# A change to a kernel

A Trainium2 kernel in raw Bass. Each change is traced through the code before it is run; then its result is given, and at the end why.

## The inputs

From the reference program:

~~~python
kernel_name = 'mk_adaln_d1_jaxref_r4_f7cf9a'
~~~

The reference program's inputs, by name, type and shape:

~~~text
L0_attn_x: float32 [4, 1024, 512]
L0_attn_ln1_g: float32 [512]
L0_attn_ln1_b: float32 [512]
L0_attn_ln2_g: float32 [512]
L0_attn_ln2_b: float32 [512]
L0_attn_tm_w: float32 [512]
L0_attn_tm_u: float32 [512]
L0_attn_tm_mu_r: float32 [512]
L0_attn_tm_mu_k: float32 [512]
L0_attn_tm_mu_v: float32 [512]
L0_attn_tm_Wr: float32 [512, 512]
L0_attn_tm_Wk: float32 [512, 512]
L0_attn_tm_Wv: float32 [512, 512]
L0_attn_tm_Wout: float32 [512, 512]
L0_attn_cm_mu_r: float32 [512]
L0_attn_cm_mu_k: float32 [512]
L0_attn_cm_Wr: float32 [512, 512]
L0_attn_cm_Wk: float32 [512, 512]
L0_attn_cm_Wv: float32 [512, 512]
L0_ffn_Wr: float32 [8, 512]
L0_ffn_Wg: float32 [8, 352, 512]
L0_ffn_Wu: float32 [8, 352, 512]
L0_ffn_Wd: float32 [8, 512, 352]
L0_ffn_Wsg: float32 [704, 512]
L0_ffn_Wsu: float32 [704, 512]
L0_ffn_Wsd: float32 [512, 704]
L0_c: float32 [4, 512]
L0_wmod: float32 [512, 3072]
~~~

## The kernel

This version passes the check below. Parts that the changes do not touch are left out, as marked.

~~~python
import math
from contextlib import ExitStack
import concourse.bass as bass
from concourse import mybir
ALU = mybir.AluOpType
ACT = mybir.ActivationFunctionType
AX = mybir.AxisListType
F32 = mybir.dt.float32
F32R = mybir.dt.float32r
I32 = mybir.dt.int32
P = 128
D = 512
# ... lines 13 to 15 left out
NT = N // P
TPB = T // P
EPS = 1e-5
E = 8
# ... lines 20 to 23 left out
R = 2 * P
# ... lines 25 to 27 left out
NJ = NPAIR + NSINGLE
FU = 15
SPLIT = 19
LAG = 4
STEPS = 2 * FU + LAG
# ... lines 33 to 37 left out
GROUPS = [(0, 8), (8, 8), (16, 8), (24, 4), (28, 4)]
GT = max(size for _, size in GROUPS)
assert all(n0 + size == n1 for (n0, size), (n1, _) in zip(GROUPS, GROUPS[1:] + [(NT, 0)]))
# ... lines 41 to 47 left out
    def done(self, n, name):
        return self.sem, n * len(self.at) + self.at[name]
# ... lines 50 to 52 left out
    def done(self, n, name):
        return self.sem_of[name], n + 1
class Tile:
    def __init__(self, pair, offset, count, first=0):
        self.pair, self.offset, self.count, self.first = pair, offset, count, first
        self.p = offset % 2
        self.n = offset if pair is None else 2 * pair + offset
        self.half = offset // 2 if pair is None else pair + offset // 2
    def back(self, d):
        return Tile(self.pair, self.offset - d, self.count, self.first)
    def real(self):
        return self.pair is not None or self.first <= self.offset < self.count
    def pairs_since(self, first):
        return Tile(self.pair, self.offset - first, NT // 2)
    def only(self, n):
        return self.pair is None and self.n == n
# ... lines 69 to 74 left out
assert sum(is_single(j) for j in range(NJ)) == NSINGLE and not is_single(NJ - 1)
EARLY0 = 2 * FU
ROUTED0 = 2 * SPLIT
LATE0 = ROUTED0 + NU
UNITS = 2 * NT + NU
class Unit:
    def __init__(self, u):
        self.u = u
        self.slot = u % 2
        self.routed = ROUTED0 <= u < LATE0
        self.early, self.late = u < ROUTED0, u >= LATE0
        if self.routed:
            k = u - ROUTED0
# ... lines 88 to 101 left out
    def first_late(self):
        return self.late and self.n == SPLIT
def slot_of(n):
    return (n - FU) % 2 if n < SPLIT else n % 2
def loads_of(n):
    if n < SPLIT:
        return (n - FU) // 2 + 1
    return len([m for m in range(FU, SPLIT) if slot_of(m) == slot_of(n)]) + (n - SPLIT) // 2 + 1
UNIT = {u: Unit(u) for u in range(EARLY0, UNITS)}
def units_of(j):
    if j < 0:
        return [ROUTED0 + j]
    if j < NJ:
        return [u for u in range(ROUTED0, LATE0) if UNIT[u].load == j]
# ... lines 116 to 118 left out
def split_places():
    hi_first, hi_middle, lo_before, lo_after = ({u: [] for u in UNIT} for _ in range(4))
    hi_first[ROUTED0 - 1].append((0, "gu"))
    lo_before[ROUTED0 - 1].append((0, "gu"))
    for j in range(NJ + 2):
# ... lines 124 to 131 left out
        elif alone:
# ... lines 133 to 144 left out
assert pieces_in_turn(HI_FIRST, HI_MIDDLE) == pieces_in_turn(LO_BEFORE, LO_AFTER)
# ... lines 146 to 148 left out
assert combined_at(NT // 2 - 1)[0] < NT
# ... lines 150 to 167 left out
    done = -lead
# ... lines 169 to 172 left out
        done = max(done, CHANNEL_UP_TO[n])
    for s in range(done, STEPS + 1):
        channel_step(Tile(None, s, NT))
def in_fused(v):
    return v.real() and v.n < 2 * FU
def group_of(n):
    return next(g for g, (n0, size) in enumerate(GROUPS) if n0 <= n < n0 + size)
def group_at(step, wait):
    for g, (n0, size) in enumerate(GROUPS):
# ... lines 182 to 187 left out
assert SCATTERED == list(range(24))
# ... lines 189 to 196 left out
def build(nc, io, out):
# ... lines 198 to 210 left out
    with ctx:
# ... lines 212 to 217 left out
        def flat(ap):
            return ap.rearrange("p a b -> p (a b)")
# ... lines 220 to 227 left out
        row_of_tile = tables.put("row_of_tile", [P, NJ], I32)
# ... lines 229 to 233 left out
        assert tables.at <= consts.at
# ... lines 235 to 240 left out
        shift = {name: after_vecs.put("shift_" + name, [P, 1, E]) for name in ("pair", "single")}
        single_from = after_vecs.put("single_from", [P, 1, E])
        assert after_vecs.at <= consts.at
# ... lines 244 to 293 left out
        assert first.at <= nc.sbuf_usable_end
        mod_rows = [ring[0:B, p, :] for ring in (h_t, hh, hin_t) for p in range(2)]
        gate_sign, gate_neg = xh[0:B, :], flat(diff1[0:B, :, :])
        second = Shelf(nc, w1_at)
# ... lines 298 to 316 left out
        second.at = max(second.at, w1_at + 8 * 4 * C * D + 4 * (2 * D + D + 8 * D))
# ... lines 318 to 338 left out
        assert second.at <= route_at
        routing = Shelf(nc, route_at)
        slots = routing.put("slots", [P, 2, NT], I32)
        w1 = routing.put("w1", [P, NT, 1])
        w2 = routing.put("w2", [P, NT, 1])
        route = {name: routing.put("route_" + name, [P, GT, E]) for name in ("iota", "ex", "sc", "oh1", "oh2")}
        slot_f = Shelf(nc, routing.at - 2 * 4 * GT * E).put("slot_f", [P, 2 * NT, 1])
        out_slots = Shelf(nc, routing.at - 4 * GT * E).put("out_slots", [P, 2, NT], I32)
        assert GT * E == 2 * NT
# ... lines 348 to 351 left out
        region = routing.put("region", [P, 1, E])
# ... lines 353 to 355 left out
        assert routing.at <= kept_at
# ... lines 357 to 361 left out
        assert made.at <= sc_at + 4 * 2 * D
# ... lines 363 to 372 left out
        assert third.at <= w1_at
# ... lines 374 to 376 left out
        assert fourth.at <= route_at
        temp = Shelf(nc, w2_at + 4 * RAW)
        count = {name: temp.put("count_" + name, [P, 1, E]) for name in ("total", "padded", "even", "paired", "single", "pair_end", "single_end")}
# ... lines 380 to 388 left out
        row_f = temp.put("row_f", [P, NJ, 1])
        assert temp.at <= w2_at + 4 * (2 * RAW - D)
# ... lines 391 to 474 left out
        tk_pe = steps("tk_pe", "turned", "cv")
# ... lines 476 to 492 left out
        pads_zero = sem("pads_zero")
        dn_pad = sem("dn_pad")
        raw_pad = sem("raw_pad")
        hid_pad = sem("hid_pad")
        route_vec = sem("route_vec")
        route_exp = sem("route_exp")
        route_pe = sem("route_pe")
        route_done = sem("route_done")
# ... lines 501 to 527 left out
            return [ap[:, c, :] for c in range(n)]
        def turn(pe, bank, rows):
            for c in range(C):
                last = pe.transpose(bank[:, c * P:(c + 1) * P], rows[:, c * P:(c + 1) * P], ident[:])
            return last
        def bank_chunks(bank):
            return bank[:].rearrange("p (c t) -> p c t", c=C)
        PS_R, PS_K, PS_T1, PS_O, PS_TR = psum[0:5]
        PS_V = psum[5:7]
        PS_R2, PS_T23, PS_K2, PS_TK = psum[0], psum[2], psum[4], psum[6]
        PS_CV = PS_K2
        PS_LG = psum[3][:, F:F + 16]
        PS_RANK = psum[3][:, F + 16:F + 16 + (GT + 1) * E].rearrange("p (t e) -> p t e", e=E)
        def mod_t_ready(t):
            batch = t.n // TPB
            return mod_t_in[batch % 2], 16 * (batch // 2) + 16
        def wait_h_rows(eng):
            for p in range(2):
                eng.wait_ge(h_out[p], 16 * (NT // 2))
        MOD_AT = [1, 2, 7, 8, 9, 14]
        MOD_DONE = MOD_AT[-1]
# ... lines 549 to 554 stand in the diff
        def load_raw_gu(sp, i, gu_rows):
            sp.dma_start(raw[i][:, 0:C * GU], gu_rows).then_inc(raw_gu_in[i], 16)
        def load_raw_dn(sp, i, dn_rows):
            whole = FK - 1
            sp.dma_start(raw[i][:, C * GU:C * GU + whole * D].rearrange("p (k d) -> p k d", k=whole),
                         dn_rows[0:whole * P, :].rearrange("(k p) d -> p k d", p=P)).then_inc(raw_dn_in[i], 16)
            sp.dma_start(raw[i][0:F - whole * P, C * GU + whole * D:RAW],
                         dn_rows[whole * P:F, :]).then_inc(raw_dn_in[i], 16)
        def wait_a2(eng):
            eng.wait_ge(*lg_vec.done(NT - 1, "copied"))
            for p in range(2):
                eng.wait_ge(xres_out[p], 16 * (NT // 2))
                eng.wait_ge(h3_out[p], 16 * (NT // 2))
        def wait_routed(eng):
            for p in range(2):
                eng.wait_ge(ys_out[p], 16 * len(range(p, NU, 2)))
        PS_X, PS_G, PS_U, PS_H, PS_RT, PS_Y = psum[0], psum[1:3], psum[3:5], psum[5], psum[6], psum[7]
        block = ctx.enter_context(nc.Block())
        @block.sync
        def _(sp):
            names = ["ln1_g", "ln1_b", "ln2_g", "ln2_b", "mu_r", "mu_k", "mu_v", "mu_r2", "mu_k2"]
# ... lines 576 to 600 left out
            for b in range(B):
                sp.dma_start(flat(mod1[:, b]), mod_d[b, 0:2 * D].partition_broadcast(P)).then_inc(mod1_in, 16)
# ... lines 603 to 615 left out
            def load_x(t):
                if t.pair is None and t.n < 3:
                    return
                row = sp.snap(t.n * P) if t.pair is not None else t.n * P
# ... lines 620 to 622 left out
            def store_h(t):
                row = sp.snap(t.n * P) if t.pair is not None else t.n * P
# ... lines 625 to 631 left out
            def load_hin(t):
                row = sp.snap(t.n * P) if t.pair is not None else t.n * P
# ... lines 634 to 637 left out
            def store_x2(t):
                row = sp.snap(t.n * P) if t.pair is not None else t.n * P
                sp.wait_ge(*x2_vec.done(t.n, "x2"))
                sp.dma_start(x2_d[bass.ds(row, P), :], hin_t[:, t.p, :]).then_inc(x2_out[t.p], 16)
            def load_x2(t):
                row = sp.snap(t.n * P) if t.pair is not None else t.n * P
# ... lines 644 to 655 left out
            def load_shared_gu(i):
                sp.dma_start(flat(gu_in[i][:]), io["sh_gu"][i]).then_inc(sw_in[i], 16)
# ... lines 658 to 665 left out
            def load_shared(t):
                if t.pair is None and t.n == 0:
                    for i in range(2):
                        load_shared_gu(i)
                if t.pair is None and t.n == 1:
# ... lines 671 to 674 left out
                if t.pair is None and t.n == 2 * TPB + LAG + 1:
                    sp.wait_ge(*base_vec.done(TPB - 1, "gated"))
                    load_gb(1)
            def later_x2(t):
                if t.pair is not None or t.n >= 2:
# ... lines 680 to 715 left out
            def store_rs(v):
                if not 0 < v.n < 2 * FU or v.p:
# ... lines 718 to 720 left out
                sp.wait_ge(*base_vec.done(tile, "base"))
                sp.dma_start(xres_d[row:row + P, :], rs_t[:]).then_inc(rs_out, 16)
            def load_scattered(n):
                if n == 0:
                    sp.wait_ge(route_ones, 2)
                    sp.wait_ge(route_const, 4)
                if n >= 2:
                    sp.wait_ge(sc_out[n % 2], 32 * (n // 2))
                sp.wait_ge(h3_out[n % 2], 16 * (n // 2) + 16)
                sp.dma_start(sc_rows[:, n % 2, :], h3_d[n * P:(n + 1) * P, :]).then_inc(sc_in[n % 2], 16)
            def load_next_scattered(t):
                for n in scattered_at(t.n + 1):
                    load_scattered(n)
            lead, _, channel_step = in_turn((load_mod, 0), (load_x2r, 0), (load_xr, 0), (load_shared, 0), (load_rs, LAG),
                                            (store_xres, 1), (store_h3, 1), (later_x2, -4), (store_rs, LAG))
            def channel_step_and_rows(t):
                if t.only(0):
                    sp.wait_ge(*rkv_pe.done(NT - 1, "v"))
                    sp.wait_ge(zero_out, 16 * (SPARE // P))
                channel_step(t)
                load_next_scattered(t)
# ... lines 742 to 753 stand in the diff
                order = n - FU
                if order >= 2:
                    sp.wait_ge(sr_in[order % 2], 16 * (order // 2))
                sp.dma_start(base[:, n, :], xres_d[n * P:(n + 1) * P, :]).then_inc(sr_in[order % 2], 16)
            expert_of = {}
            def load_gu(j):
                if j >= 2:
                    sp.wait_ge(*rw_lo_vec.done(j - 2, "gu_lo"))
                if j >= NJ:
                    load_raw_gu(sp, j % 2, io["sh_gu"][j - NJ])
                    return
                column = table_column(j)
                expert_of[j] = sp.value_load(eid[0:1, column:column + 1], min_val=0, max_val=E - 1)
                load_raw_gu(sp, j % 2, io["ex_gu"][bass.ds(expert_of[j], 1)].rearrange("a p c -> (a p) c"))
            def load_dn(j):
                if j >= 2:
                    sp.wait_ge(*rw_lo_vec.done(j - 2, "dn_lo"))
                if j >= NJ:
                    load_raw_dn(sp, j % 2, io["sh_dn"][j - NJ])
                else:
                    load_raw_dn(sp, j % 2, io["ex_dn"][bass.ds(expert_of[j], 1)].rearrange("a f d -> (a f) d"))
# ... lines 775 to 795 stand in the diff
                j, half = UNIT[ROUTED0 + k].load, UNIT[ROUTED0 + k].half
                column = table_column(j)
                first = sp.value_load(row_of_tile[0:1, column:column + 1], min_val=0,
                                      max_val=XS_ROWS - (P if is_single(j) else R))
                if k >= 2:
                    sp.wait_ge(*x_pe.done(k - 2, "turned"))
                sp.dma_start(ex_x[:, k % 2, :], xs_d[bass.ds(first + half * P, P), :]).then_inc(ex_in[k % 2], 16)
            sp.wait_ge(h3T_out, 16 * NT)
            sp.wait_ge(pad_out, 16 * E)
            for p in range(2):
                sp.wait_ge(sc_out[p], 32 * 13)
            sp.wait_ge(sc_last_out, 32 * (NT - 26))
            for k in range(3):
                load_rows(k)
            sp.wait_ge(rs_out, 16 * FU)
            def load_base(n):
                if n >= 2:
                    sp.wait_ge(fb_in[n % 2], 16 * (n // 2))
                sp.dma_start(base[:, n, :], xres_d[n * P:(n + 1) * P, :]).then_inc(fb_in[n % 2], 16)
            def routed_step(unit):
                if unit.k + 3 < NU:
                    load_rows(unit.k + 3)
                if unit.begins and unit.load < FU:
                    load_base(unit.load)
                elif unit.begins and SPLIT <= unit.load < NT:
                    load_residual(unit.load)
# ... lines 822 to 826 left out
            for u in range(ROUTED0, LATE0):
# ... lines 828 to 839 left out
        def _(pool):
# ... lines 841 to 894 left out
            def scatter(n):
                pool.wait_ge(route_vec, (group_of(n) + 1) * ROUTE_OPS)
                pool.wait_ge(sc_in[n % 2], 16 * (n // 2) + 16)
                for k in range(2):
                    pool.indirect_dma_start(xs_d, bass.IndirectOffsetOnAxis(ap=slots[:, k, n:n + 1], axis=0),
# ... lines 900 to 903 left out
            def route_consts(t):
# ... lines 905 to 912 left out
                pool.tensor_copy(region[:, 0, :], region_i[:]).then_inc(route_const, 1)
# ... lines 914 to 927 left out
            pool.memset(y_rows[:, 0, :], 0.0).then_inc(pads_zero, 1)
# ... lines 929 to 934 left out
            def scatter_last(n):
                pool.wait_ge(route_vec, (group_of(n) + 1) * ROUTE_OPS)
                pool.wait_ge(sc_last_in[n // 30], 64 if n < 30 else 32)
                for k in range(2):
                    pool.indirect_dma_start(xs_d, bass.IndirectOffsetOnAxis(ap=slots[:, k, n:n + 1], axis=0),
# ... lines 940 to 947 left out
            for pair in range(NT // 2):
                for k, (rows, arrived) in enumerate(((cb_y1, y1_in), (cb_y2, y2_in))):
                    if pair >= 2:
                        pool.wait_ge(*(cb_vec.done(pair - 2, "both") if k else cb_act.done(pair - 2, "first")))
                    for a in range(2):
                        n = 2 * pair + a
                        pool.indirect_dma_start(rows[:, pair % 2, a, :], None, ys_d,
                                                bass.IndirectOffsetOnAxis(ap=out_slots[:, k, n:n + 1], axis=0)
                                                ).then_inc(arrived[pair % 2], 16)
        @block.scalar
        def _(act):
            act.wait_ge(c_in, 16)
            act.activation(cT[:], cT[:], ACT.Silu).then_inc(silu_c, 1)
            for i, w in enumerate(ORDER):
# ... lines 962 to 964 left out
                act.activation(flat(hi[w][:]), staged[i], ACT.Copy).then_inc(wsplit_hi, 1)
# ... lines 966 to 989 left out
            def rwhi(t):
# ... lines 991 to 993 left out
                act.activation(flat(rw_hi[:]), PS_TR[:], ACT.Copy).then_inc(rw_act.sem, 1)
# ... lines 995 to 1015 left out
            def k2_of(t):
                if t.back(1).real():
                    act.wait_ge(*tk_pe.done(t.back(1).n, "turned"))
# ... lines 1019 to 1022 left out
            def k2hi(t):
                if t.back(1).real():
                    act.wait_ge(*tk_pe.done(t.back(1).n, "cv"))
                act.wait_ge(*tk_pe.done(t.n, "turned"))
                act.activation(flat(k2_hi[:]), PS_TK[:], ACT.Copy).then_inc(tk_act.sem, 1)
            def h3hi(t):
# ... lines 1029 to 1032 left out
                act.activation(flat(h3_hl[:, 0]), PS_T23[:], ACT.Copy).then_inc(t3_act.sem, 1)
# ... lines 1034 to 1038 left out
            def shared_hi(t):
                if t.pair is None and 1 <= t.n <= 2:
                    i = t.n - 1
                    act.wait_ge(sw_in[i], 16)
                    act.activation(flat(gu_hi[i][:]), flat(gu_in[i][:]), ACT.Copy).then_inc(sh_split_hi, 1)
                if t.pair is None and 3 <= t.n <= 4:
# ... lines 1045 to 1047 left out
                    act.activation(flat(dn_hi[i][:]), flat(dn_in[i][:]), ACT.Copy).then_inc(sh_split_hi, 1)
            def hidhi(u, follows=True):
# ... lines 1050 to 1052 left out
                act.activation(flat(hid_hi[:]), PS_H[:, 0:FK * P], ACT.Copy).then_inc(u_act.sem, 1)
# ... lines 1054 to 1065 left out
            def first_turned(t):
                if t.pair is None and t.n == LAG - 1:
# ... lines 1068 to 1072 left out
            def silu_of(v):
# ... lines 1074 to 1078 left out
                if v.n == 2 * FU - 1:
                    load_turned(FU + 1)
                else:
                    fused_turned(v.half + 1)
                if v.n == 2 * FU - 3:
                    act.wait_ge(*xh2_vec.done(NT - 1, "xhat"))
                    load_turned(FU)
# ... lines 1086 to 1090 left out
            def route_exp_of(g):
                if g is not None:
                    ex = route["ex"][:, 0:GROUPS[g][1], :]
                    act.wait_ge(route_vec, g * ROUTE_OPS + ROUTE_LESS_MAX)
                    act.activation(ex, ex, ACT.Exp).then_inc(route_exp, 1)
# ... lines 1096 to 1104 left out
            def routed_x_hi(k):
                if k >= 2:
                    act.wait_ge(*u_pe.done(ROUTED0 + k - 2, "up"))
                else:
                    act.wait_ge(*u_pe.done(max(u for u in UNIT if UNIT[u].early and UNIT[u].x_slot == k), "up"))
                act.wait_ge(*x_pe.done(k, "turned"))
                act.activation(flat(ex_x_hi[k % 2]), PS_X[:], ACT.Copy).then_inc(x_act.sem, 1)
            def expert_hi(j, part):
                if part == "gu":
                    act.wait_ge(*u_pe.done(LAST_OF[j - 2], "up"))
                    act.wait_ge(raw_gu_in[j % 2], 16 * (j // 2) + 16)
                    act.activation(flat(gu_hi[j % 2][:]), raw[j % 2][:, 0:C * GU], ACT.Copy).then_inc(rw_hi_act.sem, 1)
                else:
                    act.wait_ge(*u_pe.done(LAST_OF[j - 2], "down"))
                    act.wait_ge(raw_dn_in[j % 2], 32 * (j // 2) + 32)
                    act.activation(flat(dn_hi[j % 2][:]), raw[j % 2][:, C * GU:RAW], ACT.Copy).then_inc(rw_hi_act.sem, 1)
            def store_y(k):
                j, half = UNIT[ROUTED0 + k].load, UNIT[ROUTED0 + k].half
                column = table_column(j)
                first = NPAIR * R + (column - NPAIR) * P if is_single(j) else column * R + half * P
                act.wait_ge(*y_row_vec.done(k, "y"))
                act.dma_start(ys_d[first:first + P, :], y_rows[:, k % 2, :]).then_inc(ys_out[k % 2], 16)
# ... lines 1127 to 1138 stand in the diff
                unit = UNIT[u]
                for piece in HI_FIRST[u]:
                    expert_hi(*piece)
                if unit.k + 1 < NU:
                    routed_x_hi(unit.k + 1)
                hidhi(u - 1)
                for piece in HI_MIDDLE[u]:
                    expert_hi(*piece)
                silu(u, unit.slot)
                if unit.k >= NU - 2:
                    load_turned(SPLIT + unit.k - (NU - 2))
                if unit.k >= 2:
                    store_y(unit.k - 2)
            def first_product(q):
                p = q % 2
                if q >= 2 and q - 2 < COMBINED_FIRST:
                    act.wait_ge(final_out[p], 16 * (q // 2))
                elif q >= 2:
                    act.wait_ge(*cb_vec.done(q - 2, "out"))
                else:
                    act.wait_ge(*rw_lo_vec.done(NJ + 1, "dn_lo"))
# ... lines 1160 to 1180 left out
        def _(dve):
            def split_lo(i):
                w = ORDER[i]
                dve.wait_ge(wsplit_hi, i + 1)
                dve.tensor_tensor(flat(lo[w][:]), staged[i], flat(hi[w][:]).bitcast(F32),
# ... lines 1186 to 1215 left out
            def split_staged(t):
                if t.pair is None and t.n == 0:
# ... lines 1218 to 1220 left out
            def split_last(t):
                if t.pair is None and t.n == 0:
# ... lines 1223 to 1241 left out
            def h_of(t):
# ... lines 1243 to 1245 left out
                elif t.n == 0:
# ... lines 1247 to 1294 left out
            def rwlo(t):
                dve.wait_ge(*rw_act.done(t.n, "rw_hi"))
                dve.tensor_tensor(flat(rw_lo[:]), PS_TR[:], flat(rw_hi[:]).bitcast(F32),
# ... lines 1298 to 1339 left out
            def k2lo(t):
                dve.wait_ge(*tk_act.done(t.n, "k2_hi"))
                dve.tensor_tensor(flat(k2_lo[:]), PS_TK[:], flat(k2_hi[:]).bitcast(F32),
                                  ALU.subtract).then_inc(tk_vec.sem, 1)
            def y_of(t):
                dve.wait_ge(*tk_pe.done(t.n, "cv"))
# ... lines 1346 to 1378 left out
            def h3lo(t):
                dve.wait_ge(*t3_act.done(t.n, "h3_hi"))
                dve.tensor_tensor(flat(h3_hl[:, 1]), PS_T23[:], flat(h3_hl[:, 0]).bitcast(F32),
# ... lines 1382 to 1388 left out
            def pads(t):
                if t.pair is None and t.n == 0:
# ... lines 1391 to 1393 left out
                if t.pair is None and t.n == 2:
# ... lines 1395 to 1398 left out
            def shared_lo(t):
                if t.pair is None and 2 <= t.n <= 3:
                    i = t.n - 2
                    dve.wait_ge(sh_split_hi, i + 1)
                    dve.tensor_tensor(flat(gu_lo[i][:]), flat(gu_in[i][:]), flat(gu_hi[i][:]).bitcast(F32),
                                      ALU.subtract).then_inc(sh_split_lo, 1)
                if t.pair is None and 4 <= t.n <= 5:
                    i = t.n - 4
                    dve.wait_ge(sh_split_hi, i + 3)
                    dve.tensor_tensor(flat(dn_lo[i][:]), flat(dn_in[i][:]), flat(dn_hi[i][:]).bitcast(F32),
# ... lines 1409 to 1412 left out
            def hidlo_rows(u):
                dve.wait_ge(*u_act.done(u, "hid_hi"))
                dve.tensor_tensor(flat(hid_lo[:]), PS_H[:, 0:FK * P], flat(hid_hi[:]).bitcast(F32),
# ... lines 1416 to 1436 left out
            taken = [0]
            def link(instruction):
                taken[0] += 1
                instruction.then_inc(route_vec, 1)
                dve.wait_ge(route_vec, taken[0])
            def less_max(g):
                n0, size = GROUPS[g]
                mx, ex = row["mx"][:, 0:size, :], route["ex"][:, 0:size, :]
                dve.wait_ge(*lg_vec.done(n0 + size - 1, "copied"))
                link(dve.tensor_reduce(mx[:, :, 0], logits[:, n0:n0 + size, :], AX.X, ALU.max))
                link(dve.tensor_tensor(ex, logits[:, n0:n0 + size, :], mx.to_broadcast([P, size, E]), ALU.subtract))
                assert taken[0] == g * ROUTE_OPS + ROUTE_LESS_MAX
            def best(size, w, one_hot):
                scores, tmp, iota = route["sc"][:, 0:size, :], route["ex"][:, 0:size, :], route["iota"][:, 0:size, :]
# ... lines 1451 to 1456 left out
            def softmax_and_first(g):
                n0, size = GROUPS[g]
                ex, total, rec = route["ex"][:, 0:size, :], row["sum"][:, 0:size, :], row["rec"][:, 0:size, :]
                dve.wait_ge(route_exp, g + 1)
                link(dve.tensor_reduce(total[:, :, 0], ex, AX.X, ALU.add))
                link(dve.reciprocal(rec, total))
                link(dve.tensor_tensor(route["sc"][:, 0:size, :], ex, rec.to_broadcast([P, size, E]), ALU.mult))
                dve.wait_ge(route_const, 4)
                best(size, w1[:, n0:n0 + size, :], route["oh1"][:, 0:size, :])
            def second(g):
                n0, size = GROUPS[g]
                scores, oh1, oh2 = (flat(route[name][:, 0:size, :]) for name in ("sc", "oh1", "oh2"))
                link(dve.scalar_tensor_tensor(scores, oh1, -2.0, scores, ALU.mult, ALU.add))
                best(size, w2[:, n0:n0 + size, :], route["oh2"][:, 0:size, :])
                link(dve.tensor_tensor(flat(hot[:, GT - size:GT, :]), oh1, oh2, ALU.add))
                assert taken[0] == g * ROUTE_OPS + ROUTE_HOT
            def row_slots(g):
                n0, size = GROUPS[g]
                pos, tmp, sums = route["sc"][:, 0:size, :], route["ex"][:, 0:size, :], row["s1"][:, 0:size, :]
# ... lines 1476 to 1478 left out
                assert taken[0] == g * ROUTE_OPS + ROUTE_RANK
                for k, name in enumerate(("oh1", "oh2")):
                    link(dve.tensor_tensor(tmp, route[name][:, 0:size, :], pos, ALU.mult))
                    link(dve.tensor_reduce(sums[:, :, 0], tmp, AX.X, ALU.add))
                    link(dve.tensor_copy(slots[:, k, n0:n0 + size], sums[:, :, 0]))
                assert taken[0] == (g + 1) * ROUTE_OPS
# ... lines 1485 to 1494 left out
            def one_step(t):
                if t.only(-1):
                    wait_h_rows(dve)
                    dve.wait_ge(const_ready, CONSTS + 1)
                for stage_of, lag in ((logits_out, 3), (routing(3, row_slots), None), (routing(0, less_max), None),
                                      (first_col_2, -1), (x3, 1), (gated, 1), (xres, 1), (mixes_2, -1), (fused_hidlo, LAG), (mix_lo_2, -1),
                                      (stats_3, 1), (moments_3, 1), (fused_hid, LAG), (k2lo, 0), (h3lo, 2),
                                      (routing(1, softmax_and_first), None), (routing(2, second), None),
                                      (scaled_3, 1), (h3_of, 1), (stats_2, -3), (moments_2, -3), (xhat_2, -2),
                                      (fused_base, LAG), (pads, 0), (shared_lo, 0), (hot_pad, 0), (y_of, 0)):
                    s = t if lag is None else t.back(lag)
                    if lag is None or s.real():
                        stage_of(s)
            joined(3, time_lag, time_step, one_step)
            for i in range(2):
                dve.memset(raw[i][F % P:P, RAW - D:RAW], 0.0).then_inc(raw_pad, 1)
            def running(values, out):
                link(dve.tensor_tensor(summed[:], upto[:], values[:].to_broadcast([P, E, E]), ALU.mult))
                link(dve.tensor_reduce(out[:, 0, :], summed[:], AX.X, ALU.add))
            def expert_tables():
                total, padded, even, paired = (count[name] for name in ("total", "padded", "even", "paired"))
                pair_end = count["pair_end"]
                iota = route["iota"][:, 0:1, :]
                link(dve.tensor_tensor(upto[:], iota.to_broadcast([P, E, E]),
# ... lines 1519 to 1524 stand in the diff
                link(dve.tensor_scalar(even_i[:], count_i[:], -R, None, ALU.bitwise_and))
                link(dve.tensor_copy(even[:, 0, :], even_i[:]))
                running(even, pair_end)
                link(dve.tensor_scalar(pair_end[:], pair_end[:], float(NPAIR * R), None, ALU.min))
# ... lines 1529 to 1535 stand in the diff
                running(single, single_end)
                link(dve.tensor_scalar(step_single[:], padded[:], -1.0, float(REGION), ALU.mult, ALU.add))
                link(dve.tensor_tensor(step_single[:, :, 0:E - 1], step_single[:, :, 0:E - 1], paired[:, :, 1:E], ALU.add))
                link(dve.tensor_scalar(step_single[:, :, E - 1:E], step_single[:, :, E - 1:E], float(SPARE_PAIRS * R), None,
                                       ALU.add))
                dve.wait_ge(table_const, 1)
                for ends, steps_of, p0, p1 in ((pair_end, step_pair, 0, NPAIR), (single_end, step_single, NPAIR, NJ)):
                    here = [P, p1 - p0, E]
# ... lines 1544 to 1549 stand in the diff
                link(dve.tensor_reduce(row_f[:, :, 0], steps_below[:], AX.X, ALU.add))
# ... lines 1551 to 1556 stand in the diff
                link(dve.tensor_tensor(single_from[:], region[:], paired[:], ALU.add))
                link(dve.tensor_scalar(begin_single[:], begin_single[:], float(NPAIR * R), None, ALU.add))
                link(dve.tensor_tensor(begin_single[:], begin_single[:], pair_end[:], ALU.subtract))
                link(dve.tensor_tensor(begin_pair[:, :, 1:E], single_end[:, :, 0:E - 1], padded[:, :, 0:E - 1], ALU.subtract))
# ... lines 1561 to 1581 stand in the diff
            def hid_of(u):
                dve.wait_ge(*u_pe.done(u - 2, "turned"))
                hid_rows(u, UNIT[u].slot, UNIT[u].slot)
            def base_of(n):
                if n == FU:
                    dve.wait_ge(mod3_in, 16 * B)
                dve.wait_ge(*u_pe.done(2 * n + 1 + (0 if n < SPLIT else NU), "down"))
                dve.wait_ge(*base_vec.done(n - 1, "base"))
                dve.tensor_tensor(gated_t[:], PS_Y[:], mod3[:, n // TPB, :], ALU.mult).then_inc(base_vec.sem, 1)
                order = n - FU
                dve.wait_ge(sr_in[order % 2], 16 * (order // 2) + 16)
                if n >= 2 * COMBINED_FIRST:
                    dve.wait_ge(*cb_vec.done(n // 2, "out"))
                dve.wait_ge(*base_vec.done(n, "gated"))
                dve.tensor_tensor(base[:, n, :], base[:, n, :], gated_t[:], ALU.add).then_inc(base_vec.sem, 1)
            def x_lo(k):
                dve.wait_ge(*x_act.done(k, "hi"))
                dve.tensor_tensor(flat(ex_x_lo[k % 2]), PS_X[:], flat(ex_x_hi[k % 2]).bitcast(F32),
                                  ALU.subtract).then_inc(x_vec.sem, 1)
            def expert_lo(j, part):
                w_hi, w_lo = (gu_hi, gu_lo) if part == "gu" else (dn_hi, dn_lo)
                cols = slice(0, C * GU) if part == "gu" else slice(C * GU, RAW)
                dve.wait_ge(*rw_hi_act.done(j, part + "_hi"))
                dve.tensor_tensor(flat(w_lo[j % 2][:]), raw[j % 2][:, cols], flat(w_hi[j % 2][:]).bitcast(F32),
                                  ALU.subtract).then_inc(rw_lo_vec.sem, 1)
            def y_of_unit(k):
                if k >= 2:
                    dve.wait_ge(ys_out[k % 2], 16 * (k // 2))
                dve.wait_ge(*u_pe.done(ROUTED0 + k, "down"))
                dve.tensor_copy(y_rows[:, k % 2, :], PS_Y[:]).then_inc(y_row_vec.sem, 1)
# ... lines 1612 to 1628 stand in the diff
                if unit.k + 1 < NU:
                    x_lo(unit.k + 1)
                hidlo_rows(u - 1)
                for piece in LO_BEFORE[u]:
                    expert_lo(*piece)
                hid_of(u)
                for piece in LO_AFTER[u]:
                    expert_lo(*piece)
                if unit.k:
                    y_of_unit(unit.k - 1)
                else:
                    base_of(SPLIT - 1)
            def weighted(q):
                p = q % 2
                dve.wait_ge(y2_in[p], 32 * (q // 2) + 32)
                dve.wait_ge(*cb_act.done(q, "first"))
                for a in range(2):
                    last = dve.scalar_tensor_tensor(cb_out[:, p, a, :], cb_y2[:, p, a, :], w2[:, 2 * q + a, :],
                                                    cb_out[:, p, a, :], ALU.mult, ALU.add)
                last.then_inc(cb_vec.sem, 1)
                dve.wait_ge(*cb_vec.done(q, "both"))
# ... lines 1650 to 1652 left out
            def combined(q):
# ... lines 1654 to 1656 left out
                if q >= COMBINED_FIRST:
                    for n in range(2 * q, 2 * q + 2):
                        order = n - FU
# ... lines 1660 to 1664 left out
            for u in range(LATE0, UNITS):
                unit = UNIT[u]
                pairs = [q for q in range(NT // 2) if combined_at(q) == (unit.n, unit.half)]
                if unit.n == SPLIT + 1 and not unit.half:
                    for k in range(2):
                        dve.wait_ge(fb_in[k], 16 * len(range(k, FU, 2)))
# ... lines 1671 to 1691 left out
        def _(pe):
# ... lines 1693 to 1710 left out
            def r(t):
                if t.back(1).real():
                    pe.wait_ge(*sr_act.done(t.back(1).n, "sr"))
                if t.pair is None and t.n == 0:
# ... lines 1715 to 1760 left out
            def tk(t):
# ... lines 1762 to 1764 left out
                turn(pe, PS_TK, k2_t).then_inc(tk_pe.sem, 1)
            def cv(t):
                pe.wait_ge(*post2_act.done(t.n, "relu"))
                pe.wait_ge(*tk_vec.done(t.n, "k2_lo"))
                product(pe, PS_CV[:], chunks_of(k2_hi), chunks_of(k2_lo), chunks_of(hi["v2"]),
                        chunks_of(lo["v2"])).then_inc(tk_pe.sem, 1)
# ... lines 1771 to 1802 left out
            def fused_up(v):
# ... lines 1804 to 1818 left out
                if g is not None:
                    pe.wait_ge(route_vec, g * ROUTE_OPS + ROUTE_RANK)
# ... lines 1821 to 1831 left out
            def rank(g):
                n0, size = GROUPS[g]
                first = GT - size
                pe.wait_ge(route_ones, 2)
                pe.wait_ge(route_vec, g * ROUTE_OPS + ROUTE_HOT)
# ... lines 1837 to 1853 left out
            lead, _, before_rank = in_turn((later_r2, 0), (k2, 0), (fused_up, LAG), (tk, 0), (t3, 2), (fused_down, LAG), (cv, 0))
# ... lines 1855 to 1867 left out
            def up(u):
# ... lines 1869 to 1873 left out
                elif not unit.half:
# ... lines 1875 to 1877 left out
                if u == EARLY0:
                    pe.wait_ge(*lg_vec.done(NT - 1, "copied"))
                    pe.wait_ge(*u_vec.done(2 * FU - 1, "hid"))
                elif u == EARLY0 + 1:
                    pe.wait_ge(*t3_vec.done(NT - 1, "h3_lo"))
                    pe.wait_ge(*y_vec.done(NT - 1, "y"))
                else:
                    pe.wait_ge(*u_vec.done(u - 2, "hid"))
                    if u == EARLY0 + 2:
                        pe.wait_ge(route_vec, (len(GROUPS) - 1) * ROUTE_OPS + ROUTE_RANK)
# ... lines 1888 to 1896 left out
            def down(u):
                unit = UNIT[u]
                if unit.routed:
                    if unit.k:
                        pe.wait_ge(*y_row_vec.done(unit.k - 1, "y"))
                    else:
                        pe.wait_ge(*base_vec.done(SPLIT - 1, "gated"))
                    if unit.begins:
                        pe.wait_ge(*rw_lo_vec.done(unit.load, "dn_lo"))
                elif not unit.half:
                    if u != LATE0:
                        pe.wait_ge(*base_vec.done(unit.n - 1, "gated"))
                    else:
                        pe.wait_ge(*y_row_vec.done(NU - 1, "y"))
                if unit.first_late():
                    pe.wait_ge(*rw_lo_vec.done(NJ + unit.half, "dn_lo"))
                pe.wait_ge(*u_vec.done(u, "hid_lo"))
                rows_down(unit.weights, unit.routed or not unit.half, unit.routed or unit.half == 1)
            def turn_rows(k):
                if k:
                    pe.wait_ge(*x_vec.done(k - 1, "lo"))
                pe.wait_ge(ex_in[k % 2], 16 * (k // 2) + 16)
                turn(pe, PS_X, ex_x[:, k % 2, :]).then_inc(x_pe.sem, 1)
# ... lines 1920 to 1925 stand in the diff
                    fused_last_down(u - 1)
                    continue
                if u == EARLY0 + 1:
# ... lines 1929 to 1936 stand in the diff
    import numpy as np
    import concourse.bacc as bacc
    from concourse.bass_utils import run_bass_kernel_spmd as run
    def a(name):
        return np.asarray(inputs["L0_" + name])
    arrays = {"x": a("attn_x"), "cT": a("c").T, "wmod": a("wmod"), "u": a("attn_tm_u"), "wrT": a("ffn_Wr").T}
    for mine, name in (("ln1_g", "ln1_g"), ("ln1_b", "ln1_b"), ("ln2_g", "ln2_g"), ("ln2_b", "ln2_b"),
                       ("mu_r", "tm_mu_r"), ("mu_k", "tm_mu_k"), ("mu_v", "tm_mu_v"), ("mu_r2", "cm_mu_r"),
                       ("mu_k2", "cm_mu_k")):
        arrays[mine] = a("attn_" + name)
    for mine, name in (("w_r", "tm_Wr"), ("w_k", "tm_Wk"), ("w_v", "tm_Wv"), ("w_o", "tm_Wout"), ("w_r2", "cm_Wr"),
                       ("w_k2", "cm_Wk"), ("w_v2", "cm_Wv")):
        arrays[mine] = a("attn_" + name).T
    def gate_up(gate, up):
        both = np.concatenate([gate.transpose(0, 2, 1), up.transpose(0, 2, 1)], axis=2)
        return both.reshape(-1, C, P, GU).transpose(0, 2, 1, 3).reshape(-1, P, C * GU)
    arrays["sh_gu"] = gate_up(a("ffn_Wsg").reshape(2, F, D), a("ffn_Wsu").reshape(2, F, D))
    arrays["sh_dn"] = a("ffn_Wsd").T.reshape(2, F, D)
    arrays["ex_gu"] = gate_up(a("ffn_Wg"), a("ffn_Wu"))
    arrays["ex_dn"] = a("ffn_Wd").transpose(0, 2, 1)
    arrays = {name: np.ascontiguousarray(v) for name, v in arrays.items()}
# ... lines 1958 to 1964 left out
~~~

## The check

Each version is built for the chip and then run in the instruction-level simulator with its race detector on. The run must end, and the outputs must be finite and agree with the reference within bounds. A version can fail by a data race, a semaphore race, a deadlock, NaN or inf, wrong values, a read of memory that it has not written, or a refusal by the build. The simulator fills memory that was never written with NaN and refuses most reads of bytes that still belong to an earlier tile.

## Change 1, to the kernel above

~~~diff
--- before.py
+++ after.py
@@ -549,6 +549,7 @@
         CONSTS = 5
         ROUTE_OPS = 25
         ROUTE_LESS_MAX, ROUTE_HOT, ROUTE_RANK = 2, 17, 19
+        PAD_ROWS_AT = len(GROUPS) * ROUTE_OPS + 3
         def bridge(dve, which, reached):
             dve.wait_ge(*reached)
             dve.tensor_copy(bridge_col[:, which:which + 1], eps[:])
@@ -742,12 +743,7 @@
             joined(lead, time_lag, time_step, channel_step_and_rows)
             def load_last_scattered(n):
                 sp.dma_start(last_rows(n), h3_d[n * P:(n + 1) * P, :]).then_inc(sc_last_in[n // 30], 16)
-            wait_a2(sp)
-            for n in range(24, 26):
-                load_scattered(n)
-            for n in range(26, 30):
-                load_last_scattered(n)
-            sp.wait_ge(raw_pad, 2)
+            sp.wait_ge(*tk_pe.done(NT - 1, "cv"))
             for b in range(B):
                 sp.dma_start(mod3[:, b, :], mod_d[b, 5 * D:6 * D].partition_broadcast(P)).then_inc(mod3_in, 16)
             def load_residual(n):
@@ -775,21 +771,30 @@
             def pad_rows(e):
                 first = sp.value_load(pad_row[0:1, e:e + 1], min_val=e * REGION, max_val=e * REGION + N)
                 sp.dma_start(xs_d[bass.ds(first, P), :], y_rows[:, 0, :]).then_inc(pad_out, 16)
+            wait_a2(sp)
+            for n in range(24, 26):
+                load_scattered(n)
+            for n in range(26, 30):
+                load_last_scattered(n)
             for n in range(FU, FU + 2):
                 load_residual(n)
             sp.wait_ge(*base_vec.done(FU - 1, "base"))
             sp.dma_start(xres_d[(FU - 1) * P:FU * P, :], rs_t[:]).then_inc(rs_out, 16)
-            for n in range(FU + 2, SPLIT):
-                load_residual(n)
+            sp.wait_ge(pads_zero, 1)
+            sp.wait_ge(route_vec, PAD_ROWS_AT)
+            for e in range(E // 2):
+                pad_rows(e)
             for n in range(30, NT):
                 sp.wait_ge(sc_out[n % 2], 32 * 13)
                 load_last_scattered(n)
+            for e in range(E // 2, E):
+                pad_rows(e)
+            sp.wait_ge(raw_pad, 2)
             sp.wait_ge(route_done, 1)
             load_gu(0)
             load_dn(0)
-            sp.wait_ge(pads_zero, 1)
-            for e in range(E):
-                pad_rows(e)
+            for n in range(FU + 2, SPLIT):
+                load_residual(n)
             load_gu(1)
             load_dn(1)
             def load_rows(k):
@@ -1127,12 +1132,13 @@
             for u in range(EARLY0, ROUTED0):
                 unit = UNIT[u]
                 hidhi(u - 1)
+                if u == ROUTED0 - 1:
+                    routed_x_hi(0)
                 for piece in HI_FIRST[u]:
                     expert_hi(*piece)
                 silu(u, unit.slot)
                 if unit.half and unit.n + 2 < SPLIT:
                     load_turned(unit.n + 2)
-            routed_x_hi(0)
             act.wait_ge(h3T_out, 16 * NT)
             expert_hi(0, "dn")
             for u in range(ROUTED0, LATE0):
@@ -1519,6 +1525,7 @@
                                        route["iota"][:, 0, :].unsqueeze(2).to_broadcast([P, E, E]), ALU.is_le))
                 link(dve.tensor_tensor(total[:], carry[:], region[:], ALU.subtract))
                 link(dve.tensor_copy(pad_row[:], carry[:, 0, :]))
+                assert taken[0] == PAD_ROWS_AT
                 link(dve.tensor_scalar(count_i[:], total[:, 0, :], float(P - 1), None, ALU.add))
                 link(dve.tensor_scalar(count_i[:], count_i[:], -P, None, ALU.bitwise_and))
                 link(dve.tensor_copy(padded[:, 0, :], count_i[:]))
@@ -1529,7 +1536,7 @@
                 link(dve.tensor_copy(paired[:], pair_end[:]))
                 link(dve.tensor_tensor(paired[:, :, 1:E], pair_end[:, :, 1:E], pair_end[:, :, 0:E - 1], ALU.subtract))
                 link(dve.tensor_scalar(step_pair[:], paired[:], -1.0, float(REGION), ALU.mult, ALU.add))
-            def tile_tables():
+            def tile_ends():
                 padded, paired, single = (count[name] for name in ("padded", "paired", "single"))
                 pair_end, single_end = count["pair_end"], count["single_end"]
                 link(dve.tensor_tensor(single[:], padded[:], paired[:], ALU.subtract))
@@ -1544,6 +1551,8 @@
                     link(dve.tensor_tensor(below[:, p0:p1, :], ends[:].to_broadcast(here), first_row[:, p0:p1, :], ALU.is_le))
                     link(dve.tensor_tensor(steps_below[:, p0:p1, :], below[:, p0:p1, :], steps_of[:].to_broadcast(here),
                                            ALU.mult))
+            def tile_tables():
+                paired = count["paired"]
                 link(dve.tensor_reduce(eid_f[:, :, 0], below[:], AX.X, ALU.add))
                 link(dve.tensor_scalar(eid_f[:], eid_f[:], float(E - 1), None, ALU.min))
                 link(dve.tensor_copy(eid[:], eid_f[:, :, 0]))
@@ -1551,6 +1560,10 @@
                 link(dve.tensor_tensor(row_f[:, :, 0], row_f[:, :, 0], first_row[:, :, 0], ALU.add))
                 link(dve.tensor_tensor(row_f[:, NPAIR:NJ, :], row_f[:, NPAIR:NJ, :],
                                        paired[:, :, 0:1].to_broadcast([P, NSINGLE, 1]), ALU.add))
+                dve.tensor_copy(row_of_tile[:], row_f[:, :, 0]).then_inc(route_done, 1)
+            def slot_shifts():
+                padded, paired, single = (count[name] for name in ("padded", "paired", "single"))
+                pair_end, single_end = count["pair_end"], count["single_end"]
                 begin_pair, begin_single = shift["pair"], shift["single"]
                 link(dve.tensor_tensor(begin_pair[:], pair_end[:], paired[:], ALU.subtract))
                 link(dve.tensor_tensor(begin_single[:], single_end[:], single[:], ALU.subtract))
@@ -1561,21 +1574,25 @@
                 link(dve.tensor_scalar(begin_pair[:, :, 1:E], begin_pair[:, :, 1:E], -1.0, -float(NPAIR * R + REGION),
                                        ALU.mult, ALU.add))
                 link(dve.tensor_tensor(begin_pair[:, :, 1:E], begin_pair[:, :, 1:E], pair_end[:, :, 0:E - 1], ALU.add))
-                dve.tensor_copy(row_of_tile[:], row_f[:, :, 0]).then_inc(route_done, 1)
-            def result_slots():
+            every = [P, 2 * NT, E]
+            def slots_past(which):
                 past = y_rows[:, 1, :].rearrange("p (n e) -> p n e", e=E)
-                every = [P, 2 * NT, E]
-                link(dve.tensor_copy(slot_f[:, :, 0], flat(slots[:])))
-                for froms, name, added in ((region, "pair", "sc"), (single_from, "single", "ex")):
+                if which == 0:
+                    link(dve.tensor_copy(slot_f[:, :, 0], flat(slots[:])))
+                for froms, name, added in (((region, "pair", "sc"), (single_from, "single", "ex"))[which],):
                     link(dve.tensor_tensor(past, slot_f[:].to_broadcast(every), froms[:].to_broadcast(every), ALU.is_ge))
                     link(dve.tensor_tensor(past, past, shift[name][:].to_broadcast(every), ALU.mult))
                     link(dve.tensor_reduce(flat(route[added][:]), past, AX.X, ALU.add))
+            def first_slots():
+                slots_past(0)
+            def result_slots():
+                slots_past(1)
                 for added in ("sc", "ex"):
                     link(dve.tensor_tensor(slot_f[:, :, 0], slot_f[:, :, 0], flat(route[added][:]), ALU.add))
                 dve.tensor_copy(flat(out_slots[:]), slot_f[:, :, 0]).then_inc(slots_done, 1)
             LAST = len(GROUPS) - 1
-            BEFORE_HID = {0: (softmax_and_first, second), 2: (expert_tables,), 3: (result_slots,)}
-            AFTER_HID = {1: (row_slots,), 2: (tile_tables,)}
+            BEFORE_HID = {0: (softmax_and_first, second), 2: (expert_tables,), 3: (tile_tables,), 4: (first_slots,)}
+            BEHIND_HID = {1: (row_slots,), 2: (tile_ends,), 3: (slot_shifts,), 4: (result_slots,)}
             def pieces(table, u):
                 for piece in table.get(u - EARLY0, ()):
                     piece(*([LAST] if piece in (softmax_and_first, second, row_slots) else []))
@@ -1612,17 +1629,18 @@
             for u in range(EARLY0, ROUTED0):
                 unit = UNIT[u]
                 hidlo_rows(u - 1)
+                if u == ROUTED0 - 1:
+                    x_lo(0)
                 pieces(BEFORE_HID, u)
                 for piece in LO_BEFORE[u]:
                     expert_lo(*piece)
                 hid_of(u)
+                pieces(BEHIND_HID, u)
                 if not unit.half:
                     if unit.n == FU:
                         base_fused(FU - 1, 2 * FU - 1, True)
                     else:
                         base_of(unit.n - 1)
-                pieces(AFTER_HID, u)
-            x_lo(0)
             expert_lo(0, "dn")
             for u in range(ROUTED0, LATE0):
                 unit = UNIT[u]
@@ -1920,6 +1938,8 @@
             for u in range(EARLY0, UNITS):
                 if ROUTED0 <= u < LATE0 - 1:
                     turn_rows(u + 1 - ROUTED0)
+                elif u == ROUTED0 - 1:
+                    turn_rows(0)
                 turn_hid(u - 1)
                 up(u)
                 if u == EARLY0:
@@ -1929,8 +1949,6 @@
                     pe.wait_ge(*u_vec.done(EARLY0, "hid"))
                     rank(len(GROUPS) - 1)
                 down(u - 1)
-                if u == ROUTED0 - 1:
-                    turn_rows(0)
             turn_hid(UNITS - 1)
             down(UNITS - 1)
 def kernel(**inputs):
~~~

### Trace

1. Hunks in order.
 - Constants: `PAD_ROWS_AT = len(GROUPS) * ROUTE_OPS + 3`, a threshold on `route_vec`.
 - SP, first hunk: the loads into `mod3` now wait for `tk_pe.done(NT - 1, "cv")`; `wait_a2`, the loads of tiles 24 to 29 and the `raw_pad` wait move later.
 - SP, second hunk: `pad_rows` is split in halves around the last scattered loads and waits on `route_vec`; `load_residual(17)` and `(18)` move behind `load_dn(0)`.
 - ACT: `routed_x_hi(0)` moves into u = ROUTED0 - 1 (PS_X, `ex_x_hi[0]`).
 - DVE tables: an assert; `tile_tables` is split into `tile_ends`, `tile_tables` and `slot_shifts`; `route_done` now rises at the end of the new `tile_tables`.
 - DVE slots: `result_slots` is split into `first_slots` and `result_slots`; the schedule tables change.
 - DVE loop: `x_lo(0)` moves up; pieces behind hid run before `base_of`.
 - PE: `turn_rows(0)` moves to the head of u = 37.

2. Constant. Five groups times 25 gives 125, so `PAD_ROWS_AT` is 128. `row_slots` ends with `assert taken[0] == (g + 1) * ROUTE_OPS`, which is 125 for g = 4. It runs at u = 31 and `expert_tables` at u = 32. The links are `upto` (126), `total` (127) and `pad_row` (128). The assert holds, and a wait for 128 means that the `pad_row` copy is complete. SP reads `pad_row` only after that wait. Closed.

3. Does the split pad writing collide with `y_rows`? `pad_rows` reads `y_rows[:, 0, :]`, zeroed by Pool and guarded by `sp.wait_ge(pads_zero, 1)`. `slots_past` uses `y_rows[:, 1, :]`, the other half. `y_of_unit(0)` writes half 0 only after `u_pe.done(38, "down")`. PE reaches that past `turn_rows(0)`, which needs `ex_in[0]`, and SP issues that load after `sp.wait_ge(pad_out, 16 * E)`. Both halves of the pads are therefore finished. Closed.

4. Does the new place of `turn_rows(0)` deadlock? At u = 37 PE waits for `ex_in[0] >= 16`. SP reaches `load_rows(0)` after `raw_pad`, `route_done`, `pad_out` and the scatter waits. `route_done` rises on DVE at u = 33, before `hid_of(33)`. Pool's scatters need `route_vec` at 125, reached at u = 31. SP also needs `base_vec.done(FU - 1, "base")`, made by DVE at u = 30. None needs PE at u = 37. ACT at u = 37 runs `hidhi(36)` and then `routed_x_hi(0)`; PE issues `turn_rows(0)` and then `turn_hid(36)`, so both are supplied. DVE does `hidlo_rows(36)` and then `x_lo(0)`. No cycle is visible.

5. Residual loads. SP issues n = 15 and 16 early. `base_of(15)` at u = 32 waits for `sr_in[0] >= 16`; `base_of(16)` at u = 34 waits for `sr_in[1] >= 16`. `base_of(17)` at u = 36 wants `sr_in[0] >= 32`, and load 17 follows `route_done`, raised at u = 33. `load_residual(17)` itself waits for `sr_in[0] >= 16` first, so two loads never share a count in flight. Closed. The placing of `mod3` is left out, so its earlier load cannot be settled from the printed lines.

6. The slot pieces. `slot_f` covers `oh1` and `out_slots` covers `oh2`, by the two `Shelf` lines at `routing.at - 2 * 4 * GT * E` and `routing.at - 4 * GT * E`. `row_slots` at u = 31 is the last user of the one-hots. `first_slots` (u = 34, before hid) writes `slot_f` and `sc`, using `shift["pair"]` from u = 33. `result_slots` (u = 34, behind hid) writes `ex` and then adds both. The linked waits on `route_vec` order these on DVE. The width is 2 * 32 * 8 = 512 = D, so `past` fits. Closed.

7. The new meaning of `route_done`. Before, `dve.tensor_copy(row_of_tile[:], row_f[:, :, 0]).then_inc(route_done, 1)` was the last instruction of the whole table work, behind every shift computation. Now it ends `tile_tables` at u = 33 before `hid_of(33)`. `slot_shifts` runs behind `hid_of(33)`.
 Which bytes does `slot_shifts` read? Besides `region` and the shifts themselves, `padded, paired, single`, `pair_end`, `single_end`, all from `count`. They are placed by `temp = Shelf(nc, w2_at + 4 * RAW)` and `count = {name: temp.put("count_" + name, ...)}`. Each is 8 floats, 32 bytes, so `total` is at +0, `padded` at +32, `paired` at +96, `single` at +128, `pair_end` at +160 and `single_end` at +192.

8. Does anything else own those bytes? The assert `temp.at <= w2_at + 4 * (2 * RAW - D)` bounds `temp` below the last D floats of a 2 * RAW span starting at `w2_at`. The DVE writes `raw[i][F % P:P, RAW - D:RAW]` for i = 0 and 1 before the tables are made, and exactly those last D floats of `raw[1]` are kept clear. `raw` itself is allocated in lines left out, but this bound fits two buffers of RAW floats, with `temp` lying at the start of `raw[1]`. It also explains why `shift` and `single_from`, used after the old `route_done`, were put in `after_vecs` instead.

9. What orders the overwriting of `raw[1]`? `load_gu(1)` issues `sp.dma_start(raw[i][:, 0:C * GU], gu_rows)` with i = 1, starting at byte 0 of `raw[1]` and covering the `count` bytes. Its `if j >= 2` wait is skipped. The last SP waits before it are `raw_pad >= 2`, `route_done >= 1`, and the `sr_in` waits in `load_residual(17)` and `(18)`, which count DMAs only. The earlier `route_vec` wait was for 128. None waits for a DVE instruction after the `row_of_tile` copy.

10. Could another chain order it? `load_gu(0)` and `load_dn(0)` write `raw[0]` and wait for nothing on DVE. The `value_load` of `eid` reads a table finished before `route_done`. Meanwhile DVE still has `hid_of(33)`, waiting for PE's `turned` of unit 31, and the linked operations of `slot_shifts`, such as `begin_pair = pair_end - paired` and `single_from = region + paired`. The DMA write to bytes +96 and +160 is unordered against those reads. The Trainium skill's overview says that the engines run in parallel and synchronize only through semaphores, so issue positions give no order.

11. Is `tile_tables` itself affected? Its reads of `row_f`, `below`, `steps_below` and `paired` come before the increment on the in-order DVE queue with linked waits. The last copy carries the increment itself. Only `slot_shifts` falls outside the cover.

12. Weighing. Nothing traced refuses the build or hangs. The early `mod3` load stays open because its placement is left out. The main fault is the `count` reads in `slot_shifts` against the `load_gu(1)` DMA into `raw[1]`. It has no ordering edge on any schedule, so the race detector should report it before wrong slot values can be compared. The remaining doubt is the unseen allocation of `raw`, which the bound on `temp.at` supports strongly. The forecast is a data race.

Verdict before the run: it fails with a data race (chance of passing: 6 in 100).

### Result

The version failed with a data race.

~~~text
RaceCondition: Single-core race (core 0)
WRITE(raw1_180) without proper synchronization with prior op READ(count_pair_end_190) which is DVE instruction #2021, but this WRITE is only synchronized with DVE instructions through #2015. The current op is SDMA packets on HWDGE queue of SP (qSPDynamicHW) engines 0,1,2,3,4,5,6,7,8,9,10,11,12,13,14,15 (#435 on engine 0).
Prior Instruction I-10397 : DVE TensorTensor wait:S[route_vec]>=159 out=[dt.float32@shift_single_64_set:[[8, 128], [1, 8]]] in=[dt.float32@shift_single_64_set:[[8, 128], [1, 8]], dt.float32@count_pair_end_190_set:[[8, 128], [1, 8]]] op=AluOpType.subtract  update:S[route_vec]++1
Current Instruction I-1218 :  SP DMACopy out=[dt.float32@raw1_180_set:[[4352, 128], [1, 2816]], R64[SP_bcreg0_lo:SP_bcreg0_hi]] in=[dt.float32@in_ex_gu_set:R[SP_tmp_1216][[2816, 128], [1, 2816]], R64[SP_bcreg0_lo:SP_bcreg0_hi]] queue=qSPDynamicHW mode=Copy oob_is_err=True cce_op=AluOpType.bypass single_packet=False ant_dge_precooked=True  update:S[raw_gu_in1]+=16
~~~

## Trying a fix

Steps 9 and 10 found it: the raw1_180 write is the DMA of load_gu(1), and DVE #2021, behind wait 159, is link 160, begin_single minus count_pair_end_190. SP needs a wait for link 163, the last of slot_shifts, before load_gu(1); load_gu(0) and load_dn(0) can stay early.

~~~diff
--- before.py
+++ after.py
@@ -551,4 +551,5 @@
         ROUTE_LESS_MAX, ROUTE_HOT, ROUTE_RANK = 2, 17, 19
         PAD_ROWS_AT = len(GROUPS) * ROUTE_OPS + 3
+        SHIFTS_AT = PAD_ROWS_AT + 35
         def bridge(dve, which, reached):
             dve.wait_ge(*reached)
@@ -796,4 +797,5 @@
             for n in range(FU + 2, SPLIT):
                 load_residual(n)
+            sp.wait_ge(route_vec, SHIFTS_AT)
             load_gu(1)
             load_dn(1)
@@ -1575,4 +1577,5 @@
                                        ALU.mult, ALU.add))
                 link(dve.tensor_tensor(begin_pair[:, :, 1:E], begin_pair[:, :, 1:E], pair_end[:, :, 0:E - 1], ALU.add))
+                assert taken[0] == SHIFTS_AT
             every = [P, 2 * NT, E]
             def slots_past(which):
~~~

Count 163 covers every count read of slot_shifts, and route_done still covers the row_f read. The 35 links after 128 agree with the message's wait for 159 before the ninth-from-start style operand of link 160; the assert catches a miscount. SP has already issued residuals 15 to 18, so DVE reaches 163 at u = 33 without needing a later SP step. The unseen placing of mod3 and another hidden race remain the risks. Chance of passing: 85 in 100.

The patched version passed the check.

The run confirms that the patched version passes the check and that the `SHIFTS_AT` assert holds; it was not run on a chip. The wait cures the fault without excess order: link 163 itself reads `pair_end`. It gives up the overlap of `load_gu(1)` and the SP work queued behind it with the shifts. The forecast's "ninth-from-start style operand of link 160" is false: link 160 is the fifth of `slot_shifts`.

## Why change 1 failed

The deciding rule, from the Trainium skill's overview, is that engines synchronize only through semaphores. In the passing kernel `route_done` rose behind all the shift reads, so SP's wait for it, placed before `load_gu(0)`, also ordered those reads before the later write of `raw[1]` by `load_gu(1)`. A chip could overwrite `pair_end` with weights and produce wrong slots, depending on timing (not run).

The trace in hindsight. Steps 7 to 10 decided it, and they hold. Step 8 inferred the allocation of `raw` from the bound on `temp.at`, since its lines are left out; the message settles that `raw[1]` and the `count` tiles overlap. Step 5 left the earlier `mod3` load open. The patched version keeps that load and meets no simulator fault from it; that settles nothing about a chip.

To carry over. When a completion signal is moved earlier in a producer's sequence, list every operation now behind it. Check whether anything issued after the signal's wait overwrites bytes that those operations still read or write, through an overlapping allocation too, or reads bytes that they write, with no other wait that orders the two.
